# A change to a kernel

A Trainium2 kernel in raw Bass. Each change is traced through the code before it is run; then its result is given, and at the end why.

## The inputs

From the reference program:

~~~python
kernel_name = 'mk_hybrid_d1_jaxref_r8_fc9cd8'
~~~

The reference program's inputs, by name, type and shape:

~~~text
L0_attn_a_x: float32 [1, 1024, 256]
L0_attn_a_wq: float32 [2048, 256]
L0_attn_a_wk: float32 [512, 256]
L0_attn_a_wv: float32 [512, 256]
L0_attn_a_wo: float32 [256, 2048]
L0_attn_b_in_proj_w: float32 [1156, 256]
L0_attn_b_conv_w: float32 [640, 4]
L0_attn_b_conv_b: float32 [640]
L0_attn_b_dt_bias: float32 [4]
L0_attn_b_A_log: float32 [4]
L0_attn_b_D: float32 [4]
L0_attn_b_norm_w: float32 [512]
L0_attn_b_out_proj_w: float32 [256, 512]
L0_ffn_gate_w: float32 [8, 256]
L0_ffn_w_up: float32 [704, 256]
L0_ffn_w_gate: float32 [704, 256]
L0_ffn_w_down: float32 [256, 704]
L0_ffn_up_A: float32 [8, 16, 256]
L0_ffn_up_B: float32 [8, 704, 16]
L0_ffn_gate_A: float32 [8, 16, 256]
L0_ffn_gate_B: float32 [8, 704, 16]
L0_ffn_down_A: float32 [8, 16, 704]
L0_ffn_down_B: float32 [8, 256, 16]
~~~

## The kernel

This version passes the check below. Parts that the changes do not touch are left out, as marked.

~~~python
from contextlib import ExitStack
import numpy as np
import concourse.bass as bass
from concourse import mybir
F32 = mybir.dt.float32
F32R = mybir.dt.float32r
BF16 = mybir.dt.bfloat16
U16 = mybir.dt.uint16
U32 = mybir.dt.uint32
ALU = mybir.AluOpType
ACT = mybir.ActivationFunctionType
AX = mybir.AxisListType
P = 128
T = 1024
NT = T // P
D = 256
KB = D // P
HALF = T // 2
HT = NT // 2
# ... lines 20 to 43 left out
HB = -(-HID // P)
HIDP = HB * P
REST = HID % P
# ... lines 47 to 49 left out
INNER, NH, STATE, CONV = 512, 4, 64, 4
# ... lines 51 to 77 left out
def build(nc, ins, out, phases=4):
    ctx = ExitStack()
    with ctx:
# ... lines 81 to 122 left out
        PS = ctx.enter_context(nc.psum_tensor("psum", [P, 8, 512], F32))
        def bank(i):
            return PS[:, i, :]
# ... lines 126 to 139 left out
        s_cf, s_cb, s_par, s_out = sem("const_f32_in"), sem("const_bf16_in"), sem("params_in"), sem("out_stored")
# ... lines 141 to 144 left out
        def layer_norm(x_ready, xt_free, banks, banks_free):
            turn = ln_turns.pop(0)
            def xn(t):
                h, i = divmod(t, HT)
                return xn_in_xT[:, i // KB, i % KB, HALF * h:HALF * h + D]
            def need(e, name, n):
                e.wait_ge(LN[name], turn * LN_EVENTS[name] + n)
            def stats_dve(e, *tiles):
                for t in tiles:
                    x_ready(e, t)
# ... lines 155 to 158 left out
            def veps_dve(e, h):
                need(e, "aggr", HT * (h + 1))
                e.tensor_scalar(veps[:, HT * h:HT * h + HT], mv[:, HT * h:HT * h + HT, 1], LN_EPS, None,
                                ALU.add).then_inc(LN["veps"], 1)
            def rstd_pool(e, h):
                e.wait_ge(s_init, 1)
                need(e, "veps", h + 1)
                seg = slice(HT * h, HT * h + HT)
                e.tensor_tensor(rstd[:, seg], veps[:, seg], minus_half[:, seg], ALU.pow).then_inc(LN["rstd"], 1)
            def norm_dve(e, h):
                xt_free(e, h)
                need(e, "rstd", h + 1)
                for t in range(HT * h, HT * h + HT):
                    e.tensor_scalar(xn(t), x[:, t, :], mv[:, t, 0:1], rstd[:, t:t + 1],
                                    ALU.subtract, ALU.mult).then_inc(LN["xn"], 1)
            def tr_pe(e, h):
                banks_free(e, h)
                for i in range(HT):
                    need(e, "xn", HT * h + i + 1)
                    for k in range(KB):
                        m = e.transpose(bank(banks[h][k])[:, i * P:(i + 1) * P],
                                        xn(HT * h + i)[:, k * P:(k + 1) * P], ident)
                m.then_inc(LN["tr"], 1)
            def hi_act(e, h):
                need(e, "tr", h + 1)
                for k in range(KB):
                    e.activation(xT[:, HI, k, HALF * h:HALF * h + HALF], bank(banks[h][k]),
                                 ACT.Copy).then_inc(LN["hi"], 1)
            def lo_dve(e, h):
                for k in range(KB):
                    need(e, "hi", 2 * h + k + 1)
                    seg = slice(HALF * h, HALF * h + HALF)
                    e.tensor_tensor(xT[:, LO, k, seg], bank(banks[h][k]), f32(xT[:, HI, k, seg]),
# ... lines 192 to 199 left out
        def early(phase, stage, e, *args):
            if stage in phase["next"]:
                phase["next"][stage](e, *args)
        def attention():
# ... lines 204 to 223 left out
            s_q, s_qt, s_mask = sem("q_mm"), sem("q_ev"), sem("masked")
# ... lines 225 to 228 left out
            ln = layer_norm(lambda e, t: e.wait_ge(s_x[t // HT], 16), lambda e, h: None, ((0, 1), (2, 3)),
# ... lines 230 to 314 left out
            def pe(e):
# ... lines 316 to 424 left out
                for i in range(STEPS):
# ... lines 426 to 429 left out
                    if i == NU + 2:
                        early(phase, "tr0", e)
# ... lines 432 to 437 left out
                    if i == NU + 3:
                        early(phase, "logits0", e)
                    if i == NU + 4:
                        early(phase, "logits_tr0", e)
                early(phase, "lora_a0", e)
                early(phase, "base_x0", e)
            def act(e):
# ... lines 445 to 464 left out
                def exps(u, some=None):
# ... lines 466 to 468 left out
                    rows, parts, p = probs(u)
                    for n in range(parts) if some is None else some:
                        m = e.activation(p[:, n, :], p[:, n, :], ACT.Exp, bias=NEGM[0:rows, u % 4, n:n + 1],
                                         accum_out=DEN[0:rows, u % 4, n:n + 1])
# ... lines 473 to 502 left out
                for i in range(STEPS):
# ... lines 504 to 513 left out
                    if i == NU + 2:
                        early(phase, "hi0", e)
            def dve(e):
# ... lines 517 to 519 left out
                ln["stats"](e, *range(HT))
                ln["veps"](e, 0)
                ln["norm"](e, 0)
                ln["stats"](e, *range(HT, NT))
# ... lines 524 to 536 left out
                def recip(u):
                    rows, parts, p = probs(u)
# ... lines 539 to 541 left out
                    e.tensor_scalar(DENG[0:rows, u % 4, 0:parts], DEN[0:rows, u % 4, 0:parts], 1e-9, None,
                                    ALU.max).then_inc(s_dg, 1)
                    e.wait_ge(s_dg, u + 1)
                    e.reciprocal(RDEN[0:rows, u % 4, 0:parts], DENG[0:rows, u % 4, 0:parts]).then_inc(s_rd, 1)
                def row_max(u):
                    g, j = units[u]
                    rows, parts, masked = probs(u)
# ... lines 549 to 556 left out
                    e.tensor_tensor(masked, bank(u % 2)[0:rows, 0:n].rearrange("p (n k) -> p n k", n=parts),
                                    (cb[0:rows, B_M0:B_M1] if j == 0 else cb[0:rows, B_M1:B_END])
                                    .rearrange("p (n k) -> p n k", n=parts), ALU.add).then_inc(s_mask, 1)
# ... lines 560 to 562 left out
                    e.tensor_reduce(NEGM[0:rows, u % 4, 0:parts], masked, AX.X, ALU.max, negate=True).then_inc(s_max, 1)
# ... lines 564 to 584 left out
                def add(n):
                    e.wait_ge(s_y, n + 1)
                    if n >= NT:
                        e.wait_ge(s_add, n - NT + 1)
                    e.tensor_tensor(x[:, n % NT, :], bank(7)[:, 0:D], x[:, n % NT, :], ALU.add).then_inc(s_add, 1)
                for i in range(STEPS):
# ... lines 591 to 598 left out
                    if i == NU + 1:
                        early(phase, "norm0", e)
                    if i in y_tile:
                        add(y_tile[i])
                        if y_tile[i] >= (KV - 1) * NT:
                            early(phase, "stats", e, y_tile[i] % NT)
                    for step, stage in ((NU, "veps0"), (NU + 2, "lo0"), (NU + 3, "logits_copy0"), (NU + 4, "split0")):
                        if i == step:
                            early(phase, stage, e)
            def pool(e):
# ... lines 609 to 617 left out
                def normalise(u):
                    rows, parts, p = probs(u)
                    e.wait_ge(s_rd, u + 1)
                    r = RDEN[0:rows, u % 4, 0:parts]
# ... lines 622 to 626 left out
                    z = pz[0:rows, u % 3]
# ... lines 628 to 647 left out
                early(phase, "rstd0", e)
            def x_ready(e, t):
# ... lines 650 to 657 left out
            phase.update(sync=sync, pe=pe, act=act, dve=dve, pool=pool, x_ready=x_ready, queries_done=queries_done,
# ... lines 659 to 671 left out
        F_EVENTS = dict(lg=2, lgt=2, lgr=2, lgc=2, m8=NT, ix=NT, ixf=2, hot=4, top_dve=7, top_pe=4, ex=SLOTS,
                        wb=4, wbc=4, u=4, uhi=4, ulo=4, mk=4, mk0=2, mk1=2, mk2=2, um=16,
                        da=4, dd0=4, dd=4, dh=4, dl=4, y=4, add=4)
# ... lines 675 to 677 left out
        FS = {n: sem(f"ffn_{n}") for n in F_EVENTS}
        TOP_DVE = {n: i + 1 for i, n in enumerate(("mt", "gm", "dg", "nmc", "rs", "wt", "wlo"))}
        TOP_PE = {n: i + 1 for i, n in enumerate(("mtT", "nm", "sum", "wT"))}
        def ffn(tag, first, before):
# ... lines 682 to 700 left out
            wr_rhs = at(f"{tag}_weight_rows_rhs", [P, 2, HT, P], F32R, A_W + 20480)
# ... lines 702 to 707 left out
            turn = 0 if first else 1
            N = 2 * HB
            def need(e, name, n):
                e.wait_ge(FS[name], turn * F_EVENTS[name] + n)
            ln = layer_norm(before["x_ready"], before["xt_free"], ((before["spare"], 0), (6, 7)),
# ... lines 713 to 738 left out
            def sync(e):
                if not first:
# ... lines 741 to 757 left out
            def logits_tr(e, h):
                need(e, "lgt", h + 1)
                for i in range(HT):
# ... lines 761 to 763 left out
            def top(e, h):
                seg = slice(32 * h, 32 * h + 32)
                need(e, "lgr", h + 1)
                e.tensor_reduce(lg[:, seg].rearrange("p (t n) -> p t n", t=HT),
                                bank((1, 6)[h])[:, 0:HT * GW_K].rearrange("p (t w n) -> p t n w", t=HT, w=2),
                                AX.X, ALU.add).then_inc(FS["lgc"], 1)
                need(e, "lgc", h + 1)
                for t in range(HT * h, HT * h + HT):
                    e.max(m8[:, t, :], lg[:, 8 * t:8 * t + 8]).then_inc(FS["m8"], 1)
                need(e, "m8", HT * (h + 1))
                if h:
                    e.tensor_reduce(MT, m8[:, :, 0:2].rearrange("p t k -> p k t"), AX.X, ALU.max).then_inc(FS["top_dve"], 1)
            def top_index(e, h):
                seg = slice(32 * h, 32 * h + 32)
                for t in range(HT * h, HT * h + HT):
                    e.max_index(idx[:, 8 * t:8 * t + 8], m8[:, t, :], lg[:, 8 * t:8 * t + 8]).then_inc(FS["ix"], 1)
                need(e, "ix", HT * (h + 1))
                e.tensor_copy(lg[:, seg], idx[:, seg]).then_inc(FS["ixf"], 1)
            def lora_a(e, h, parts=(0, 1)):
                if h == 0:
                    weights(e, [0])
                    before["banks_free2"](e)
                else:
                    need(e, "mk0", 1)
                    need(e, "mk1", 1)
                for which in parts:
                    for k in range(KB):
# ... lines 791 to 796 stand in the diff
            ORDER = list(range(HB)) + [0, 1, 2, HB - 1] + list(range(3, HB - 1))
            PACKED = [i for i in range(N) if ORDER[i] == HB - 1]
            assert len(ORDER) == N and PACKED[0] == MASK_STEP + 1
            def masks(e, h, s):
                need(e, "hot", 2 * h + s + 1)
                if h == 0:
                    need(e, "ulo", 2)
                elif s == 0:
                    need(e, "t1", MASK_STEP)
                else:
                    need(e, "mk0", 2)
                for t in range(HT):
                    m = e.matmul(bank(MASK_BANK[h][s])[:, t * P:(t + 1) * P], hot[:, s, HT * h + t, :], identb,
                                 start=True, stop=True)
                m.then_inc(FS["mk"], 1)
            def to_bank(i, which):
                return bank(i % 2 if i in PACKED else 2 * which + i % 2)
            def base_x(e, i, parts=(0, 1)):
                h, b = i // HB, ORDER[i]
                weights(e, [1 + b])
                if i == 0:
                    before["banks_free2"](e)
                if i == 1:
# ... lines 820 to 834 left out
            def pe(e):
# ... lines 836 to 871 left out
                e.transpose(bank(7)[:, 2 * P:3 * P], w_rep, ident).then_inc(FS["top_pe"], 1)
                base_lora(e, 1)
                second(0)
                weigh(0)
                def down(i):
                    h, b = i // HB, ORDER[i]
                    opens, closes = i % HB == 0, i % HB == HB - 1
                    if i == 0:
                        need(e, "wbc", 4)
                        need(e, "ulo", 4)
                    if h == 1 and opens:
                        need(e, "dd0", 2)
                    for s in range(SLOTS):
                        need(e, "chl", 2 * i + s + 1)
                        if i in PACKED:
                            if s == 0:
                                e.wait_ge(s_fwx, 1)
                            need(e, "cx", 2 * h + s + 1)
                            for w in (HI, LO):
                                m = e.matmul(bank(6 + s), blk(HI, b, FB_DA, ER), ch_hl[:, i % 2, s, w, :],
                                             start=False, stop=closes and w == LO)
                        else:
                            m = three(e, bank(6 + s), lambda w: blk(w, b, FB_DA, ER),
# ... lines 895 to 906 stand in the diff
                                             mix_hl[:, i % 2, w, t * P:(t + 1) * P], blk(HI, b, FB_DN, D),
                                             start=False, stop=False, skip_group_check=True)
                            continue
                        m = three(e, bank(4 + t // 2)[:, (t % 2) * D:(t % 2 + 1) * D],
                                  lambda w: mix_hl[:, i % 2, w, t * P:(t + 1) * P],
                                  lambda w: blk(w, b, FB_DN, D),
                                  opens and t % 2 == 0, False, skip_group_check=True)
                    m.then_inc(FS["d"], 1)
                def lora_down(h):
                    weights(e, [NPIECE - 1])
                    for t in range(HT):
                        if t % 2 == 0:
                            need(e, "dl", 2 * h + t // 2 + 1)
# ... lines 920 to 926 stand in the diff
                        base_x(e, i)
                        if i == 2:
                            weigh(1)
                        if i == MASK_STEP + 1:
                            masks(e, 1, 0)
                        base_lora(e, i)
                    if i == N:
                        early(phase, "tr0", e)
                    if 2 <= i <= N:
                        second(i - 1)
                    if i == MASK_STEP + 1:
                        masks(e, 1, 1)
                    if i == HB + 2:
                        lora_down(0)
                    if i == N + 1:
                        early(phase, "in_proj0", e)
                    if i >= 2:
                        down(i - 2)
                early(phase, "in_proj_z0", e)
                lora_down(1)
            def act(e):
                def split(*pieces):
                    if first:
# ... lines 950 to 959 left out
                if first:
# ... lines 961 to 978 left out
                def silu(i, s):
                    need(e, "ab"[s], i + 1)
                    if i >= 1:
                        need(e, f"t{s}", i)
                    packed = i in PACKED
                    rows, at_rows = (slice(0, REST), slice(REST, P)) if packed else (slice(0, P), slice(0, P))
                    e.activation(sil[at_rows, s, :], bank(i % 2)[rows, :], ACT.Silu).then_inc(FS[f"sil{s}"], 1)
# ... lines 986 to 989 left out
                silu(0, 0)
                need(e, "top_dve", TOP_DVE["wlo"])
                for t in range(HT):
# ... lines 993 to 998 left out
                silu(0, 1)
# ... lines 1000 to 1004 left out
                    e.activation(ch_hl[:, i % 2, s, HI, :], ch[:, i % 2, s, :], ACT.Copy).then_inc(FS["chh"], 1)
                def hi_parts(i):
                    if first and i == 0:
                        weights(e, [3])
                    if i < N - 1:
                        hi_slot(i, 0)
                    hi_slot(i, 1)
                    if i == 0:
                        weights_out(1)
                    need(e, "mix", i + 1)
                    e.activation(mix_hl[:, i % 2, HI, :], mix[:, i % 2, :], ACT.Copy).then_inc(FS["mxh"], 1)
                def lora_hi(h):
                    for n, cols in enumerate(LORA_COLS):
                        need(e, "dd", 2 * h + n + 1)
                        if h:
                            need(e, "y", n + 1)
                        e.activation(d_hl[:, HI, cols], dd[:, 2, cols], ACT.Copy).then_inc(FS["dh"], 1)
                for i in range(N + 1):
                    if i == HB + 2:
                        lora_hi(0)
                    if i == MASK_STEP + 1:
                        mask_out(1, 0)
                    if 1 <= i < N:
# ... lines 1028 to 1037 stand in the diff
                        hi_parts(i - 1)
                    if i == 1:
                        split(5)
                    if i == 2:
                        split(6, 7)
                    if i == MASK_STEP and first:
                        e.wait_ge(s_fwl, HB + 1)
                        stacked = slice(F_BLK + (HB - 1) * FB + FB_DN, F_BLK + HB * FB)
                        e.activation(w_hl[0:REST, HI, stacked], f32(w_hl[0:REST, LO, stacked]),
                                     ACT.Copy).then_inc(s_fwx, 1)
                    if i == N - 5:
                        early(phase, "w_hi0", e)
                    if i == N - 3:
                        early(phase, "w_hi_out", e)
                    if i == N - 1:
                        early(phase, "hi0", e)
                early(phase, "w_hi_in", e)
                lora_hi(1)
            def dve(e):
                def split(*pieces):
                    if first:
                        for n in pieces:
                            w_lo(e, n)
                def one_hot(h):
                    need(e, "ixf", h + 1)
                    seg = slice(HT * h, HT * h + HT)
                    for s in range(SLOTS):
                        e.tensor_tensor(hot[:, s, seg, :], repeat(cb[:, B_ECOL:B_ECOL + P], HT),
# ... lines 1066 to 1077 left out
                def gated(i, s):
# ... lines 1079 to 1082 left out
                    rows = slice(REST, P) if packed else slice(0, P)
                    e.tensor_tensor(tt[rows, s, :], to_bank(i, 1)[rows, :], sil[rows, s, :],
                                    ALU.mult).then_inc(FS[f"t{s}"], 1)
                def masked(h, *parts):
                    for n in parts:
                        s, which, w = n // 4, n // 2 % 2, n % 2
                        if n == 0:
                            need(e, "ulo", 2 * h + 2)
                            need(e, "mk0", h + 1)
                        if n == 4:
                            need(e, "mk2", h + 1)
                        e.tensor_tensor(um_hl[:, h, s, which, w, :], f32(us_hl[:, h, which, w, :]),
                                        mT[:, (0, 2)[s], half(h)], ALU.mult).then_inc(FS["um"], 1)
# ... lines 1096 to 1107 left out
                masked(0, 0)
# ... lines 1109 to 1112 left out
                masked(0, 1)
                need(e, "top_pe", TOP_PE["nm"])
                e.tensor_copy(NM, bank(7)[:, P:P + 2]).then_inc(FS["top_dve"], 1)
                masked(0, 2, 3)
# ... lines 1117 to 1126 left out
                masked(0, 4, 5)
                need(e, "wrh", 1)
                e.scalar_tensor_tensor(out=wr, in0=f32(wr), scalar=par[:, CS_LO:CS_LO + 1], in1=bank(7)[:, 2 * P:3 * P],
                                       op0=ALU.mult, op1=ALU.add).then_inc(FS["top_dve"], 1)
                gated(0, 0)
                masked(0, 6, 7)
# ... lines 1133 to 1148 left out
                def mixed(i):
# ... lines 1150 to 1155 left out
                    e.tensor_tensor(mix[:, i % 2, :], ch[:, i % 2, 0, :], ch[:, i % 2, 1, :], ALU.add).then_inc(FS["mix"], 1)
                def lo_slot(i, s):
                    need(e, "chh", 2 * i + s + 1)
                    rows = slice(REST, P) if i in PACKED else slice(0, P)
                    e.tensor_tensor(ch_hl[rows, i % 2, s, LO, :], ch[rows, i % 2, s, :],
                                    f32(ch_hl[rows, i % 2, s, HI, :]), ALU.subtract).then_inc(FS["chl"], 1)
                def lo_parts(i):
                    if i < N - 1:
                        lo_slot(i, 0)
                    lo_slot(i, 1)
                    need(e, "mxh", i + 1)
                    rows = slice(REST, P) if i in PACKED else slice(0, P)
                    e.tensor_tensor(mix_hl[rows, i % 2, LO, :], mix[rows, i % 2, :],
                                    f32(mix_hl[rows, i % 2, HI, :]), ALU.subtract).then_inc(FS["mxl"], 1)
                def lora_mask(h):
                    if h:
                        need(e, "dl", 2 * h)
                    for s in range(SLOTS):
                        need(e, "da", 2 * h + s + 1)
                        e.scalar_tensor_tensor(out=dd[:, s, :], in0=bank(6 + s), scalar=ALPHA, in1=mT[:, s, half(h)],
                                               op0=ALU.mult, op1=ALU.mult).then_inc(FS["dd0"], 1)
                    need(e, "dd0", 2 * (h + 1))
                    for cols in LORA_COLS:
                        e.tensor_tensor(dd[:, 2, cols], dd[:, 0, cols], dd[:, 1, cols], ALU.add).then_inc(FS["dd"], 1)
                    for n, cols in enumerate(LORA_COLS):
                        need(e, "dh", 2 * h + n + 1)
                        if h:
# ... lines 1183 to 1194 stand in the diff
                    if i == 0:
                        a_lo(1)
# ... lines 1197 to 1203 stand in the diff
                        masked(1, 2, 3)
                    if i == HB + 3:
                        early(phase, "stats", e, *range(HT))
                        early(phase, "veps0", e)
# ... lines 1208 to 1243 stand in the diff
                for t in range(HT):
                    m = e.tensor_scalar(wr_rhs[:, 1, t, :], f32(wr), par[:, WR_HALF + HT + t:WR_HALF + HT + t + 1], None,
                                        ALU.mult)
                m.then_inc(FS["wr1"], 1)
                def zeros(h, s):
                    need(e, f"ch{s}", PACKED[h])
                    e.memset(tt[0:REST, s, :], 0.0).then_inc(FS["z"], 1)
                def stacked_rows(h):
                    i = PACKED[h]
                    need(e, "z", 2 * h + 2)
                    need(e, "d", i - 1)
                    for s in range(SLOTS):
                        need(e, f"ch{s}", i + 1)
                        e.tensor_copy(ch_hl[0:REST, i % 2, s, LO, :], ch[REST:P, i % 2, s, :]).then_inc(FS["cx"], 1)
                        need(e, "cx", 2 * h + s + 1)
                    need(e, "mix", i + 1)
                    e.tensor_copy(mix_hl[0:REST, i % 2, LO, :], mix[REST:P, i % 2, :]).then_inc(FS["mx"], 1)
                    need(e, "mx", h + 1)
                zeros(0, 0)
                zeros(0, 1)
                stacked_rows(0)
                zeros(1, 0)
                early(phase, "rstd0", e)
                zeros(1, 1)
                stacked_rows(1)
            def split0(e):
                if first:
                    for n in (0, 1):
                        w_lo(e, n)
            phase.update(early_stages(ln))
            phase.update(sync=sync, pe=pe, act=act, dve=dve, pool=pool, split0=split0,
# ... lines 1275 to 1281 stand in the diff
                         um0_done=lambda e: need(e, "b", HB), um1_done=lambda e: need(e, "b", N),
                         tt_done=lambda e: need(e, "ch1", N), base_done=lambda e: need(e, "t1", N))
            return phase
        def mixer(before):
            GAP = A_V + 2 * F_END * 4
            m_raw = at("ssd_w_raw", [P, M_END], F32, A_Q)
            W0 = 2 * KB * P
            assert M_CUTS[1] == W0 and M_CUTS[2] - M_CUTS[1] == M_CUTS[3] - M_CUTS[2] == 2 * W0
            w0 = [at(f"ssd_w0_{n}", [P, W0], F32R, o)[:, :] for n, o in (("hi", A_Q + 14336), ("lo", A_Q + 73728))]
            wz_hl = at("ssd_w_z_hl", [P, 2, 2 * W0], F32R, A_Q + 16384)
            wc_hl = at("ssd_w_conv_hl", [P, 2, 2 * W0], F32R, A_Q + 24576)
            w_out = [at(f"ssd_w_out_{n}", [P, NH * D], F32R, o)[:, :] for n, o in (("hi", GAP), ("lo", A_Q + 75776))]
            assert 4 * M_END <= 14336
            sd = at("ssd_small", [P, 13 * 32], F32, GAP + 4096)
            assert GAP + 4096 + 13 * 128 <= A_W
            zs = at("silu_z", [P, NH, T], F32, A_W + 8192)
            dt_in = at("dt_in", [P, T], F32, A_W + 24576)
            cb_pre = at("conv_cb", [P, T], F32, A_W + 28672)
            xs = at("xs", [P, NH, T], F32, A_Q + 32768)
            xsD = at("xs_D", [P, NH, T], F32, A_Q + 49152)
            bcT = at("bcT", [P, 2, T], F32, A_Q + 65536)
            halo = small[:, 0:CB * (CONV - 1)].rearrange("p (b k) -> p b k", b=CB)
            parts = small[:, 64:64 + CB * (CONV - 1)].rearrange("p (b k) -> p b k", b=CB)
            carry = small[:, 32:32 + CB * (CONV - 1)].rearrange("p (b k) -> p b k", b=CB)
# ... lines 1306 to 1336 left out
            ln = layer_norm(before["x_ready"], before["xt_free"], ((0, 2), (1, 3)),
# ... lines 1338 to 1345 left out
            is_conv = lambda b: b != 1 and b < CB
            convs = [n for n, (b, h) in enumerate(order) if is_conv(b)]
            others = [n for n, (b, h) in enumerate(order) if not is_conv(b)]
            NC = len(convs)
            CONV_RUNS = ((0,), (1,), (2, 3), (4,), (5,), (6, 7), (8, 9))
            def cv_at(i, tap):
                done = 0
                for run in CONV_RUNS:
                    if i in run:
                        return done + (tap - 1) * len(run) + run.index(i) + 1
                    done += TAPS * len(run)
            def cv_count(i):
                return cv_at(i - 1, TAPS)
            def bank_taken(e, n):
                if n in convs:
                    e.wait_ge(S["cv"], cv_count(convs.index(n) + 1))
                else:
                    e.wait_ge(S["ipz"], others.index(n) + 1)
            def piece(n):
                return slice(M_CUTS[n], M_CUTS[n + 1])
            def w_part(b, which, k):
                if b < 2:
                    return w0[which][:, (b * KB + k) * P:(b * KB + k + 1) * P]
# ... lines 1369 to 1375 stand in the diff
            def w_lo0(e):
                e.wait_ge(S["wh"], W_ORDER.index("0") + 1)
                e.tensor_tensor(w0[LO], m_raw[:, piece(0)], f32(w0[HI]), ALU.subtract).then_inc(S["wl"], 1)
                e.wait_ge(S["wl"], WL_ORDER.index("0") + 1)
                second = lambda w: w0[w][:, KB * P:2 * KB * P].rearrange("p (k n) -> p k n", k=KB)[:, :, NH:DT_ROWS]
                e.tensor_copy(second(HI), f32(second(LO))).then_inc(S["wl"], 1)
            def w_hi_out(e):
                for h in range(NH):
                    o = M_OUT + h * D
                    m = e.activation(w_out[HI][:, h * D:(h + 1) * D], m_raw[:, o:o + D], ACT.Copy,
                                     scale=par[:, PR_NW + h:PR_NW + h + 1])
                m.then_inc(S["wh"], 1)
            def w_lo_out(e):
                e.wait_ge(S["wh"], W_ORDER.index("out") + 1)
                for h in range(NH):
                    o = M_OUT + h * D
                    m = e.scalar_tensor_tensor(out=w_out[LO][:, h * D:(h + 1) * D], in0=m_raw[:, o:o + D],
                                               scalar=par[:, PR_NW + h:PR_NW + h + 1],
                                               in1=f32(w_out[HI][:, h * D:(h + 1) * D]), op0=ALU.mult, op1=ALU.subtract)
                m.then_inc(S["wl"], 1)
            def w_hi_in(e):
                before["um1_done"](e)
                e.activation(wz_hl[:, HI, :], m_raw[:, piece(2)], ACT.Copy).then_inc(S["wh"], 1)
# ... lines 1399 to 1407 left out
            def in_proj(e, n):
                b, h = order[n]
                e.wait_ge(S["wl"], WL_ORDER.index("0" if b < 2 else "c" if b < CB else "z") + 1)
# ... lines 1411 to 1413 left out
                if b == 1:
                    e.wait_ge(S["wl"], WL_ORDER.index("dt") + 1)
# ... lines 1416 to 1440 left out
            def pe(e):
# ... lines 1442 to 1466 left out
                def decays(c):
# ... lines 1468 to 1475 left out
                    rows = rhs_cs.rearrange("p h l -> p (h l)")
                    e.matmul(bank(0), sel[:, c % 2, :], rows, start=True, stop=False)
# ... lines 1478 to 1521 left out
                def project(c):
                    if c == 0:
                        e.wait_ge(S["wl"], WL_ORDER.index("out") + 1)
# ... lines 1525 to 1539 left out
                for i in range(NT + 3):
# ... lines 1541 to 1544 left out
                    if i == NT + 1:
                        early(phase, "tr0", e)
# ... lines 1547 to 1551 left out
                for stage in ("logits0", "lora_a0", "logits_tr0", "base_x0"):
                    early(phase, stage, e)
            def act(e):
# ... lines 1555 to 1572 left out
                def silu(i):
                    b, h = order[convs[i]]
                    e.wait_ge(S["cv"], cv_count(i + 1))
                    if h:
                        e.wait_ge(S["join"], CONVS.index(b) + 1)
                    if b == 0:
                        e.wait_ge(S["bcz"], 1)
                        for n, rows in enumerate((slice(STATE, P), slice(0, STATE))):
                            m = e.activation(bcT[0:STATE, n, half(h)], cb_pre[rows, half(h)], ACT.Silu)
                        m.then_inc(S["sl"], 1)
                        return
                    e.activation(dst(b)[:, half(h)], dst(b)[:, half(h)], ACT.Silu).then_inc(S["sl"], 1)
# ... lines 1585 to 1591 left out
                silu(0)
                last_tap(8)
                last_tap(9)
                silu(1)
# ... lines 1596 to 1605 left out
                silu(2)
                silu_z(16)
                silu(3)
                silu_z(17)
                silu(4)
# ... lines 1611 to 1613 left out
                for i in range(NC // 2, NC):
                    silu(i)
                e.wait_ge(S["cm"], 3)
                e.activation(DA, DA, ACT.Exp).then_inc(S["da"], 1)
                for i in range(NT + 2):
# ... lines 1619 to 1648 left out
                    if i in (0, HT - 1):
                        h = i // (HT - 1)
# ... lines 1651 to 1661 left out
                early(phase, "hi0", e)
            def dve(e):
                ln["stats"](e, *range(HT, NT))
                ln["veps"](e, 1)
                def conv(*run):
                    for n, d in enumerate(range(1, CONV)):
                        for i in run:
# ... lines 1669 to 1675 left out
                            e.scalar_tensor_tensor(out=out[:, d:HALF], in0=src[:, 0:HALF - d], scalar=tap,
                                                   in1=out[:, d:HALF], op0=ALU.mult, op1=ALU.add).then_inc(S["cv"], 1)
# ... lines 1678 to 1683 left out
                e.tensor_reduce(t3(V), bank(7)[:, 0:NT * DT_ROWS].rearrange("p (t w h) -> p t h w", t=NT, w=2),
                                AX.X, ALU.add).then_inc(S["dt_dve"], 1)
                e.wait_ge(S["dt_dve"], 1)
                e.tensor_tensor(t3(V), t3(V), repeat(par[:, PR_DTB:PR_DTB + NH], NT), ALU.add).then_inc(S["dt_dve"], 1)
# ... lines 1688 to 1697 left out
                e.scalar_tensor_tensor(out=cm, in0=f32(cm), scalar=par[:, CS_LO:CS_LO + 1], in1=bank(0)[:, 0:P],
                                       op0=ALU.mult, op1=ALU.add).then_inc(S["cm"], 1)
# ... lines 1700 to 1702 left out
                for i in range(NT + 4):
                    if i >= 4:
                        c = i - 4
                        e.wait_ge(S["O"], c + 1)
                        e.tensor_scalar(VE[:, c:c + 1], bank(6 + c % 2)[:, D:D + 1], 1.0 / INNER, 1e-5, ALU.mult,
                                        ALU.add).then_inc(S["ve"], 1)
# ... lines 1709 to 1718 left out
                    if 2 <= i < NT + 2:
# ... lines 1720 to 1722 left out
                        if c < SUMMED:
# ... lines 1724 to 1726 left out
                            e.tensor_reduce(g2s[:, c % 2, :], g2[c % 2].rearrange("p h l -> p l h"), AX.X,
                                            ALU.add).then_inc(S["gs"], 1)
                    if 1 <= i <= NT:
                        c = i - 1
                        new = st[(c + 1) % 2]
                        if c < NT - 1:
                            e.wait_ge(S["St"], c + 1)
                            add = bank(5).rearrange("p (h l) -> p h l", h=NH)
                            if c:
                                e.wait_ge(S["st1"], c)
                                e.wait_ge(S["Y"], c)
                                e.tensor_tensor(new, add, st_t, ALU.add).then_inc(S["st"], 1)
                            else:
                                e.tensor_copy(new, add).then_inc(S["st"], 1)
# ... lines 1741 to 1744 left out
                        e.wait_ge(S["xd"], (NH - 1) * (1 if c < HT else 2))
                        e.wait_ge(S["xda"], 1 if c < HT else 2)
                        e.tensor_tensor(gy[c % 2], bank(4).rearrange("p (h l) -> p h l", h=NH), xsD[:, :, tile(c)],
                                        ALU.add).then_inc(S["y"], 1)
                    if i == NT + 3:
                        early(phase, "logits_copy0", e)
                    if i >= 4:
                        c = i - 4
                        e.wait_ge(S["ri"], c + 1)
                        e.scalar_tensor_tensor(out=x[:, c, :], in0=bank(6 + c % 2)[:, 0:D], scalar=RI[:, c:c + 1],
                                               in1=x[:, c, :], op0=ALU.mult, op1=ALU.add).then_inc(S["fin"], 1)
                        early(phase, "stats", e, c)
                        if c == HT - 1:
                            early(phase, "veps0", e)
                    if i == NT:
                        early(phase, "norm0", e)
                    if i == NT + 1:
                        early(phase, "lo0", e)
            t3 = lambda a: a.rearrange("p (t h) -> p t h", h=NH)
            def pool(e):
# ... lines 1765 to 1767 left out
                for i, b in enumerate(CONVS):
# ... lines 1769 to 1774 left out
                    e.tensor_tensor(carry[:, b, 0:2], carry[:, b, 0:2], parts[:, b, 0:2], ALU.add).then_inc(S["part"], 1)
                    e.wait_ge(S["part"], 2 * i + 2)
                    e.tensor_tensor(carry[:, b, 0:1], carry[:, b, 0:1], parts[:, b, 2:3], ALU.add).then_inc(S["carry"], 1)
# ... lines 1778 to 1788 left out
                def join(i):
# ... lines 1790 to 1793 left out
                    e.tensor_tensor(out, out, carry[:, b, :], ALU.add).then_inc(S["join"], 1)
# ... lines 1795 to 1797 left out
                step(e.tensor_scalar(U1, E1, 1.0, None, ALU.add))
                step(e.tensor_scalar(D1, U1, -1.0, None, ALU.add))
                step(e.tensor_scalar(Z1, D1, 0.0, None, ALU.is_equal))
                step(e.tensor_tensor(N1, D1, Z1, ALU.add))
# ... lines 1802 to 1805 left out
                step(e.tensor_tensor(N1, L1, Z1, ALU.add))
                step(e.tensor_tensor(SP, N1, SP, ALU.mult))
                step(e.tensor_tensor(DT, SP, RL, ALU.add))
                e.wait_ge(S["wl"], len(WL_ORDER))
# ... lines 1810 to 1815 left out
                e.tensor_scalar(mask_r, repeat(upto, NH), -1.0, -MASKED, ALU.add, ALU.mult).then_inc(S["mb"], 1)
                join(0)
                e.wait_ge(S["cm"], 2)
                for h in range(NH):
                    m = e.tensor_scalar(rhs_cs[:, h, :], f32(cm), par[:, CS_RA + h:CS_RA + h + 1],
                                        par[:, CS_RB + h:CS_RB + h + 1], ALU.mult, ALU.add)
                m.then_inc(S["rhs"], 1)
                def select(c):
                    if c >= 2:
                        e.wait_ge(S["de"], c - 1)
                    e.tensor_scalar(sel[:, c % 2, :], f32(cm), par[:, CS_LA + c:CS_LA + c + 1],
                                    par[:, CS_LB + c:CS_LB + c + 1], ALU.mult, ALU.add).then_inc(S["sel"], 1)
# ... lines 1828 to 1834 left out
                for i in range(NT + 4):
                    if i == NT:
                        early(phase, "rstd0", e)
# ... lines 1838 to 1864 left out
            phase.update(w_hi0=w_hi0, w_lo0=w_lo0, w_hi_out=w_hi_out, w_lo_out=w_lo_out, w_hi_in=w_hi_in,
                         w_lo_z=w_lo_z, w_lo_conv=w_lo_conv, in_proj0=in_proj0, in_proj_z0=in_proj_z0)
            phase.update(sync=sync, pe=pe, act=act, dve=dve, pool=pool, spare=5, banks_free=banks_free,
                         banks_free2=banks_free2, us_free=lambda e: e.wait_ge(S["y"], NT),
                         x_ready=lambda e, t: e.wait_ge(S["fin"], t + 1),
                         xt_free=lambda e, h: e.wait_ge(S["ip"], 2 * NB),
                         free=lambda e: e.wait_ge(S["fin"], NT))
            return phase
        att = attention()
        chain = [att]
        if phases >= 2:
            chain.append(ffn("f0", True, chain[-1]))
        if phases >= 3:
            chain.append(mixer(chain[-1]))
        if phases >= 4:
            chain.append(ffn("f1", False, chain[-1]))
        for front, behind in zip(chain, chain[1:]):
            front["next"].update(behind)
        block = ctx.enter_context(nc.Block())
        @block.sync
        def _(e):
            for h in range(2):
                rows = ins["x"][HALF * h:HALF * h + HALF, :].rearrange("(t p) d -> p t d", p=P)
                e.dma_start(x[:, HT * h:HT * h + HT, :], rows).then_inc(s_x[h], 16)
                if h == 0:
                    e.dma_start(cf, ins["cf"]).then_inc(s_cf, 16)
# ... lines 1891 to 1901 stand in the diff
                if n == 1:
                    e.wait_ge(s_par, 16)
                ph["pe"](e)
        @block.scalar
        def _(e):
            for n, ph in enumerate(chain):
                if n == 2:
                    e.wait_ge(s_par, 16)
                ph["act"](e)
        @block.vector
        def _(e):
            for n, ph in enumerate(chain):
                if n == 1:
                    e.wait_ge(s_par, 16)
                    e.wait_ge(s_cf, 16)
                ph["dve"](e)
        @block.gpsimd
        def _(e):
            for ph in chain:
                ph["pool"](e)
def constants():
    r, c = np.arange(P)[:, None], np.arange(P)[None, :]
    cf = np.concatenate([r == c, r > c, r <= c, np.ones((P, P))], 1)
# ... lines 1925 to 1987 left out
def kernel(**inputs):
# ... lines 1989 to 1992 left out
    ins = {k[3:]: nc.dram_tensor(k, v.shape, mybir.dt.from_np(v.dtype), kind="ExternalInput").ap()
# ... lines 1994 to 1998 left out
~~~

## The check

Each version is built for the chip and then run in the instruction-level simulator with its race detector on. The run must end, and the outputs must be finite and agree with the reference within bounds. A version can fail by a data race, a semaphore race, a deadlock, NaN or inf, wrong values, a read of memory that it has not written, or a refusal by the build. The simulator fills memory that was never written with NaN and refuses most reads of bytes that still belong to an earlier tile. The race detector takes semaphore waits and drains, with what follows from them, as order. Queue order serves between TensorE's matmuls and transposes, except in the row-tile case below; on another engine it does not order a compute instruction's write after an earlier compute instruction's read, whatever the distance. It also counts as data races, when nothing orders them, two engines on one PSUM bank and 32-partition quadrant, reads included; two matmuls from different row tiles of one tiling mode into one bank and quadrant; and two Pool instructions in which different Q7 cores both read or both write the same 16 partitions, the cores being counted from each operand's start partition. A wait on an engine's compute instruction covers its earlier compute instructions. Most reads of SBUF or PSUM bytes last written under another tensor's name are refused, padding included.

## Change 1, to the kernel above

~~~diff
--- before.py
+++ after.py
@@ -791,6 +791,10 @@
                         m = three(e, bank(4 + which), lambda w: upA(which, w, k),
                                   lambda w: xT[:, w, k, half(h)], k == 0, k == KB - 1)
                     m.then_inc(FS["u"], 1)
+            def by_tile(h):
+                return h == 1 and not first
+            def added(t):
+                return t - HT + 3 if by_tile(t // HT) else t // 2 + 1
             MASK_BANK = ((4, 5), (3, 3))
             LORA_COLS = (slice(0, HALF // 2), slice(HALF // 2, HALF))
             MASK_STEP = HB - 2
@@ -895,12 +899,12 @@
                                       lambda w: ch_hl[:, i % 2, s, w, :], opens, closes)
                         if closes:
                             m.then_inc(FS["da"], 1)
-                    if h == 1 and opens:
-                        need(e, "add", 2)
                     need(e, "mxl", i + 1)
                     if i in PACKED:
                         need(e, "mx", h + 1)
                     for t in range(HT):
+                        if h == 1 and opens and t % 2 == 0:
+                            need(e, "add", t // 2 + 1)
                         if i in PACKED:
                             for w in (HI, LO):
                                 m = e.matmul(bank(4 + t // 2)[:, (t % 2) * D:(t % 2 + 1) * D],
@@ -920,7 +924,7 @@
                         m = three(e, bank(4 + t // 2)[:, (t % 2) * D:(t % 2 + 1) * D],
                                   lambda w: d_hl[:, w, t * P:(t + 1) * P], lambda w: w_hl[:, w, F_DB:F_DB + D],
                                   False, True, skip_group_check=True)
-                        if t % 2:
+                        if t % 2 or by_tile(h):
                             m.then_inc(FS["y"], 1)
                 for i in range(N + 2):
                     if 2 <= i < N:
@@ -1028,10 +1032,10 @@
                         silu(i, 0)
                     if i == 1:
                         split(4)
+                    if i >= 2:
+                        silu(i - 1, 1)
                     if i == N:
                         hi_slot(i - 1, 0)
-                    if i >= 2:
-                        silu(i - 1, 1)
                     if i == MASK_STEP + 1:
                         mask_out(1, 1)
                     if i >= 1:
@@ -1183,12 +1187,14 @@
                             need(e, "y", n + 1)
                         e.tensor_tensor(d_hl[:, LO, cols], dd[:, 2, cols], f32(d_hl[:, HI, cols]),
                                         ALU.subtract).then_inc(FS["dl"], 1)
-                def add(h):
-                    for b in range(2):
-                        need(e, "y", 2 * h + b + 1)
-                        t = HT * h + 2 * b
-                        e.tensor_tensor(x[:, t:t + 2, :], bank(4 + b).rearrange("p (t n) -> p t n", t=2),
-                                        x[:, t:t + 2, :], ALU.add).then_inc(FS["add"], 1)
+                def add(h, *banks):
+                    for b in banks:
+                        for n in range(2 if by_tile(h) else 1):
+                            t, nt = (HT * h + 2 * b + n, 1) if by_tile(h) else (HT * h + 2 * b, 2)
+                            need(e, "y", added(t + nt - 1))
+                            e.tensor_tensor(x[:, t:t + nt, :],
+                                            bank(4 + b).rearrange("p (t n) -> p t n", t=2)[:, n:n + nt, :],
+                                            x[:, t:t + nt, :], ALU.add).then_inc(FS["add"], 1)
                 for i in range(N + 1):
                     if i == HB + 2:
                         lora_mask(0)
@@ -1197,7 +1203,7 @@
                     if i == MASK_STEP + 1:
                         masked(1, 0, 1)
                     if i == MASK_STEP + 2:
-                        masked(1, 4, 5, 6, 7)
+                        masked(1, 4, 5)
                     if i < N and i != 1:
                         slot(i, 0)
                     if i == MASK_STEP + 1:
@@ -1208,36 +1214,38 @@
                     if i == HB + 4:
                         early(phase, "norm0", e)
                     if i == HB + 2:
+                        add(0, 0)
                         gated(i - 1, 1)
-                        add(0)
-                    if i == N:
-                        lo_slot(i - 1, 0)
+                        add(0, 1)
                     if i >= 1:
                         if i == 1:
                             gated(1, 0)
                         slot(i - 1, 1)
+                        if i == N:
+                            lo_slot(i - 1, 0)
                         mixed(i - 1)
                         if i == 1:
                             slot(1, 0)
                         lo_parts(i - 1)
                     if i == MASK_STEP + 1:
                         mask_diff(1)
+                    if i == MASK_STEP + 2:
+                        masked(1, 6, 7)
                     if 1 <= i <= 4:
                         split(i + 3)
                     if i == MASK_STEP - 2:
                         top_index(e, 1)
                     if i == MASK_STEP - 1:
                         one_hot(1)
-                    if i == N - 5:
-                        early(phase, "w_lo0", e)
                     if i == N - 2:
                         early(phase, "w_lo_out", e)
                     if i == N - 1:
                         early(phase, "lo0", e)
+                        early(phase, "w_lo0", e)
                 early(phase, "w_lo_z", e)
                 lora_mask(1)
                 early(phase, "w_lo_conv", e)
-                add(1)
+                add(1, 0, 1)
             def pool(e):
                 ln["rstd"](e, 1)
                 need(e, "top_dve", TOP_DVE["wlo"])
@@ -1275,7 +1283,7 @@
                          logits0=lambda e: logits(e, 0), logits_copy0=lambda e: logits_copy(e, 0),
                          logits_tr0=lambda e: logits_tr(e, 0),
                          lora_a0=lambda e: lora_a(e, 0), base_x0=lambda e: base_x(e, 0, (0,)),
-                         x_ready=lambda e, t: need(e, "add", t // 2 + 1),
+                         x_ready=lambda e, t: need(e, "add", added(t)),
                          xt_free=lambda e, h: need(e, "a", HB * (h + 1)),
                          free=lambda e: need(e, "add", 4),
                          banks_free=lambda e: need(e, "t1", N - 1),
@@ -1369,7 +1377,7 @@
                 w, o = (wc_hl, 2) if b < CB else (wz_hl, CB)
                 return w[:, which, ((b - o) * KB + k) * P:((b - o) * KB + k + 1) * P]
             W_ORDER = ("0", "out", "z", "c")
-            WL_ORDER = ("0", "dt", "out", "z", "c")
+            WL_ORDER = ("out", "0", "dt", "z", "c")
             def w_hi0(e):
                 e.wait_ge(S["raw"], 16 * 4)
                 e.activation(w0[HI], m_raw[:, piece(0)], ACT.Copy).then_inc(S["wh"], 1)
@@ -1891,11 +1899,12 @@
             for ph in chain:
                 ph["sync"](e)
             last = chain[-1]
-            for t in range(0, NT, 2):
-                last["x_ready"](e, t + 1)
-                rows = out[P * t:P * (t + 2), :].rearrange("(t p) d -> p t d", p=P)
-                e.dma_start(rows, x[:, t:t + 2, :]).then_inc(s_out, 16)
-            e.wait_ge(s_out, 16 * NT // 2)
+            stores = [(t, 2) for t in range(0, HT, 2)] + [(t, 1) for t in range(HT, NT)]
+            for t, nt in stores:
+                last["x_ready"](e, t + nt - 1)
+                rows = out[P * t:P * (t + nt), :].rearrange("(t p) d -> p t d", p=P)
+                e.dma_start(rows, x[:, t:t + nt, :]).then_inc(s_out, 16)
+            e.wait_ge(s_out, 16 * len(stores))
         @block.tensor
         def _(e):
             for n, ph in enumerate(chain):
~~~

### Trace

1. Hunks in order.
- New helpers `by_tile(h)` (true for h == 1 in the second ffn only) and `added(t)`, which gives counts for semaphores `y` and `add`.
- `down`: the wait on `add` moves into the tile loop, at t = 0 and 2, before banks 4 and 5.
- `lora_down`: `y` goes up after every tile when `by_tile(h)`, otherwise after odd tiles.
- ACT: `silu(N-1, 1)` now precedes `hi_slot(N-1, 0)` at i == N; this touches `sil`, `ch_hl`, `chh`.
- `add(h, *banks)`: one instruction per tile when `by_tile(h)`; this touches banks 4 and 5, `x`, `y`, `add`.
- DVE loop: `masked(1, 6, 7)` goes later; `add(0, 0)` goes before `gated(i-1, 1)` at HB+2; `lo_slot(N-1, 0)` goes after `slot(N-1, 1)`; `w_lo0` goes from N-5 to N-1; `add(1, 0, 1)`.
- `x_ready` uses `added(t)`; `WL_ORDER` puts "out" first; the stores go two tiles at a time for t < HT, then one tile at a time.

2. Helpers. HT = 4. In the first ffn, `added(t)` is t//2+1: 1,1,2,2,3,3,4,4. In the second, tiles 0..3 give 1,1,2,2 and tiles 4..7 give t-4+3 = 3,4,5,6. `need` adds turn * 4, and the first ffn raises `y` and `add` by 4 each, so the second starts from 4. It raises them by 6, past `F_EVENTS`, but no third turn exists. `free` asks for `add` 4, which in the second ffn would be too early; `front["next"]` of the last phase gets nothing from the chain, so no later phase calls it.

3. `down` at i = HB. Does each bank have its own release? t = 0 waits for `add` 1, which `add(0, 0)` gives after reading bank 4; t = 2 waits for `add` 2, from bank 5. t = 1 and t = 3 follow on the same queue. PACKED is HB-1 and HB+3, so the opening step takes the ordinary branch. The release per bank is whole.

4. `add(0, 0)` before `gated(HB+1, 1)`: can this lock? `add(0, 0)` waits for `y` 1, from `lora_down(0)` at PE step HB+2. Before that, PE runs base_x(HB+2), base_lora(HB+2) and second(HB+1). By `to_bank`, HB+2 reuses the banks of HB, whose `gated(HB, 1)` belongs to DVE step HB+1. `lora_down(0)` needs `dl` 1 and 2, from `lora_mask(0)`, which opens DVE step HB+2; its `dh` comes from `lora_hi(0)`, the first call of ACT step HB+2. Nothing printed needs `t1` of HB+1 before `lora_down(0)`. The bodies of base_x and second are left out in part, so this closes on the printed lines only.

5. ACT and DVE at i == N. `silu(N-1, 1)` waits for `b` N and `t1` N-1. PE step N runs `tr0`, then second(N-1). DVE runs `slot(N-1, 1)`, then `lo_slot(N-1, 0)`, which waits for `chh` 2(N-1)+1; ACT gives that by `hi_slot(N-1, 0)` right after the silu. `hi_parts(N-1)` skips slot 0 by `if i < N - 1`, so the counts stay in order. No cycle appears.

6. `masked(1, 6, 7)` at i = HB, after `lo_parts(HB-1)`. The `um` order stays 0..7 for h = 1. Slot 1's products are for second(HB), at PE step HB+1, while the DVE calls now ahead of it concern HB-1 and HB slot 0. The `um` wait lines are left out; by the visible order there is no cycle.

7. `WL_ORDER`. DVE issue order is now `w_lo_out` (N-2), `w_lo0` (N-1, two increments), z, c, which agrees with ("out", "0", "dt", "z", "c"). Inside `w_lo0`, the wait is for index("0")+1 = 2: "out" plus the subtract. `in_proj` waits for 2 or 3; `project` waits for 1, which is `w_lo_out`'s last instruction. `w_lo0` follows `lo0`, which waits through `hi0` for `tr0` at PE step N; `in_proj0` is at PE step N+1, so neither waits on the other in a circle. `W_ORDER` is unchanged: `w_hi0` N-5, `w_hi_out` N-3.

8. Stores. The pairs are (0,2), (2,2), (4,1)…(7,1), waiting for `added` of 1, 3, 4, 5, 6, 7 = 1, 2, 3, 4, 5, 6 over the base. The final wait is 16 * 6. Each wait is given by the add that writes those tiles.

9. Now the per-tile tail of the second ffn, h = 1. The PE loop of `lora_down(1)`, with D = 256 and a bank of 512 fp32:
- t = 0: waits for `dl` 3, writes `bank(4 + t // 2)` = bank 4, columns 0..255, `y` becomes 3 (over the base).
- t = 1: no wait, because of `if t % 2 == 0`; writes bank 4, columns 256..511, `y` becomes 4.
- t = 2: `dl` 4, bank 5, columns 0..255, `y` 5. t = 3: bank 5, columns 256..511, `y` 6.
The DVE runs `add(1, 0, 1)`: b = 0, n = 0 gives t = 4, nt = 1, `need(e, "y", added(4))` = 3, then reads `bank(4)…[:, 0:1, :]`, columns 0..255.

10. Question: what orders that read of bank 4 against the t = 1 matmuls into bank 4? `y` 3 is raised by the t = 0 matmul alone, so the DVE may start while PE issues t = 1. PE waits for nothing of the DVE between t = 0 and t = 1; its next wait, `dl` 4, comes at t = 2 and was raised in `lora_mask(1)`, before the add. The columns are disjoint, yet the Trainium skill's PSUM page says engines collide by bank and 32-partition quadrant, not by address, and that a TensorE write against a VectorE read on one is an error. Both accesses span all 128 partitions.

11. Does another wait close it? `early(phase, "w_lo_conv", e)` stands between `lora_mask(1)` and the add, but in the last ffn `phase["next"]` is empty, so it does nothing. `lora_mask(1)` waits for `da` and `dh`, both before the t = 1 matmuls. The removed form waited for 2h+b+1 with `y` raised only at odd t, so both tiles of a bank were written before the read. The same hole repeats for bank 5: the add of tile 6 waits for `y` 5, while t = 3 still writes bank 5.

12. Weighing. The counts, `wl` order, stores and moved calls agree on the printed lines, and no lock was found. The unordered pair in bank 4 in the second ffn's tail exists on every schedule, since no semaphore path joins the t = 1 matmuls and the add of tile 4. The values would likely be right in plain simulation, but the race detector counts two engines on one bank and quadrant. The forecast is a data race, as a PSUM bank conflict between PE and DVE.

Verdict before the run: it fails with a data race (chance of passing: 4 in 100).

### Result

The version failed with a data race.

~~~text
PsumBankConflict: PSUM bank conflict (core 0): DVE READ(psum) and the earlier PE WRITE(psum) both use PSUM bank 4, partitions 0-31, and nothing orders them: the earlier instruction is PE instruction #2714 and engine DVE is only synchronized with PE instructions through #2711.
Prior Instruction I-3905 :  PE Matmult out=[dt.float32@psum_set+2304:[[4096, 128], [1, 256]]] in=[dt.float32r@ffn_w_hl_63_set+7424:[[15360, 128], [1, 256]], dt.float32r@f1_d_hl_154_set+640:[[1024, 128], [1, 128]]] start_tensor_calc=False stop_tensor_calc=True tile_size=(128, 128) tile_position=(0, 0)  update:S[ffn_y]++1
Current Instruction I-7373 : DVE TensorTensor wait:S[ffn_y]>=7 out=[dt.float32@x_resid_53_set+1024:[[2048, 128], [1, 256]]] in=[dt.float32@psum_set+2048:[[4096, 128], [1, 256]], dt.float32@x_resid_53_set+1024:[[2048, 128], [1, 256]]] op=AluOpType.add  update:S[ffn_add]++1
~~~

## Trying a fix

Step 10 found this: DVE I-7373 waits `ffn_y` >= 7, covering PE #2711, while PE #2714, I-3905, is the t = 1 write of bank 4. Both tiles' adds must wait for their bank's last write; the bank 5 adds share the line.

~~~diff
--- before.py
+++ after.py
@@ -1192,5 +1192,5 @@
                         for n in range(2 if by_tile(h) else 1):
                             t, nt = (HT * h + 2 * b + n, 1) if by_tile(h) else (HT * h + 2 * b, 2)
-                            need(e, "y", added(t + nt - 1))
+                            need(e, "y", added(HT * h + 2 * b + 1))
                             e.tensor_tensor(x[:, t:t + nt, :],
                                             bank(4 + b).rearrange("p (t n) -> p t n", t=2)[:, n:n + nt, :],
~~~

In the second ffn the adds of tiles 4 and 5 now wait for `y` 4 over the base, those of 6 and 7 for 6, so each bank is fully written before it is read. In the other cases the counts stay 2h+b+1. `lora_down` gives 6 without waiting for these adds, so no lock arises. The per-tile adds and stores remain. The remaining risk is a later fault hidden behind the message, though little follows it besides the stores. Chance of passing: 92 in 100.

The patched version passed the check.

The run confirms that asking for the count of the bank's last tile orders the reads of banks 4 and 5 after their writes; on a chip the patched version was not run. It cures the fault and keeps the per-tile adds and stores. It gives up the overlap of an even tile's add with the odd tile's matmuls. Raising `y` in `lora_down` only after odd tiles, with its counts adapted, would also do.

## Why change 1 failed

The deciding rule, in the check and on the skill's PSUM page, goes by bank and 32-partition quadrant, not by column. Before the change, `if t % 2:` put the increment of `y` on the last matmul of a bank's second tile, so the wait for it covered every write of that bank.

On hardware the result can be wrong too: the PSUM page measures a TensorE write overlapping a VectorE read as `PSUM_COLLISION`, with wrong data read. This kernel was not run there.

The trace in hindsight. Steps 9 and 10 decided it, and they hold.

Step 7 is false where it says "`in_proj` waits for 2 or 3": the code also asks for index("c") + 1 = 5 and index("z") + 1 = 4 for the later blocks. The order it checks still holds.

Step 11 is false where it puts all of `dh` before the t = 1 matmuls. At t = 0 `lora_down(1)` asks only for `dl` 3, which follows `dh` 3, so nothing orders `dh` 4 against those matmuls. The step also leaves out that `lora_mask(1)` waits for `dl` 2, `dd0`, and `y` 1 and 2. None of these waits comes from the t = 1 matmuls, so its conclusion stands.

Steps 4 and 6 rested on left-out bodies. The patched version keeps those moved calls and ran to its end, so the doubts about locks there are settled in the simulator. The same hole in bank 5 (tile 6 against t = 3, step 11) was not reached by the failing run; the patched wait removes it too.

To carry over. When a change splits a wait on a PSUM bank into waits per tile, check whether the producer still writes the other half of that bank after the earlier increment. Disjoint columns do not separate two engines; only another bank or quadrant does, or an order between the two accesses, such as a wait that covers the write.
